# A change to a kernel

A Trainium2 kernel in raw Bass. Each change is traced through the code before it is run; then its result is given, and at the end why.

## The inputs

From the reference program:

~~~python
kernel_name = 'mk_lm_tower_d1_tok_ids1024_r4_34e422'
~~~

The reference program's inputs, by name, type and shape:

~~~text
x: int32 [16, 128]
L0_tok_level_emb: float32 [32, 256]
L0_attn_Wq: float32 [256, 256]
L0_attn_bq: float32 [256]
L0_attn_Wk: float32 [256, 64]
L0_attn_bk: float32 [64]
L0_attn_Wv: float32 [256, 64]
L0_attn_bv: float32 [64]
L0_attn_Wo: float32 [256, 256]
L0_attn_bo: float32 [256]
L0_ffn_W1: float32 [1024, 256]
L0_ffn_b1: float32 [1024]
L0_ffn_W2: float32 [256, 1024]
L0_ffn_b2: float32 [256]
~~~

## The kernel

This version passes the check below. Parts that the changes do not touch are left out, as marked.

~~~python
from contextlib import ExitStack
import concourse.bass as bass
from concourse import mybir
F32 = mybir.dt.float32
F32R = mybir.dt.float32r
BF16 = mybir.dt.bfloat16
I32 = mybir.dt.int32
ALU = mybir.AluOpType
ACT = mybir.ActivationFunctionType
AX_X = mybir.AxisListType.X
P = 128
OPEN_TOKENS = (40, 91, 123)
CLOSE_TOKENS = (41, 93, 125)
EMB_SCALE = 0.15
EPS = 1e-5
ABSENT = -1e30
def level_tower(nc, x, emb, Wq, bq, Wk, bk, Wv, bv, Wo, bo, W1, b1, W2, b2, out):
    B, S = x.shape
    L, D = emb.shape
    KVD = Wk.shape[1]
    HD = 16
    KV = KVD // HD
    G = D // HD // KV
    F = W1.shape[0]
    KC = D // P
    FC = F // P
    BG = P // L
    NG = B // BG
    HALF = NG // 2
    H2 = G // 2
    GB = BG * KV
    RH = HALF * P
    VW = KVD + KV
# ... lines 34 to 36 left out
    with ctx:
        def sb(name, shape, dt=F32):
            return ctx.enter_context(nc.sbuf_tensor(name, shape, dt))
        def sem(name):
            return ctx.enter_context(nc.semaphore(name))
        pswt = [ctx.enter_context(nc.psum_tensor(f"pswt{i}", [P, 512], F32)) for i in range(2)]
        psmisc = [ctx.enter_context(nc.psum_tensor(f"psmisc{i}", [P, 512], F32)) for i in range(2)]
        psg = [ctx.enter_context(nc.psum_tensor(f"psg{i}", [P, 512], F32)) for i in range(NG)]
# ... lines 45 to 55 stand in the diff
        bo_bc = sb("bo_bc", [P, D])
        b2_bc = sb("b2_bc", [P, D])
        b1c = sb("b1c", [P, FC])
        w1 = sb("w1", [P, FC, D])
# ... lines 60 to 66 stand in the diff
        bm = sb("bm", [P, BG])
        km = sb("km", [P, KV])
        pidx = sb("pidx", [P, 1], I32)
        pint = sb("pint", [P, 3], I32)
# ... lines 71 to 80 stand in the diff
        oh = sb("oh", [P, NG, S], F32R)
        cnt = sb("cnt", [P, NG])
        neg = sb("neg", [P, NG], BF16)
# ... lines 84 to 92 stand in the diff
        rs1 = sb("rs1", [P, 1])
        xn1 = sb("xn1", [P, D])
        xT1 = sb("xT1", [P, KC, P])
        qs = sb("qs", [P, P], F32R)
        ktm = sb("ktm", [P, P])
# ... lines 98 to 103 stand in the diff
        ms = sb("ms", [64, NG, P], F32R)
        et = sb("et", [P, NG, BG, P])
        rec = sb("rec", [P, NG, GB])
# ... lines 107 to 112 left out
        ve2 = sb("ve2", [P, NG])
        rs2 = sb("rs2", [P, NG])
        xn2 = sb("xn2", [P, NG, D])
# ... lines 116 to 125 stand in the diff
        hr = sb("hr", [P, NHB, RH])
        hh = sb("hh", [P, NHB, RH], F32R)
# ... lines 128 to 132 left out
        d_tok, d_emb, d_wq, d_wk, d_wv, d_bq, d_bk, d_bv = (sem("d_" + n) for n in "tok emb wq wk wv bq bk bv".split())
        d_bo, d_b1, d_b2 = (sem("d_" + n) for n in "bo b1 b2".split())
        d_w1 = [sem(f"d_w1_{i}") for i in range(2)]
        d_w2 = [sem(f"d_w2_{i}") for i in range(2)]
        d_wo = [sem(f"d_wo_{i}") for i in range(4)]
        d_out = sem("d_out")
        c_ones = sem("c_ones")
        c_iota = sem("c_iota")
        c_misc = sem("c_misc")
        c_pnum = sem("c_pnum")
        c_ident = sem("c_ident")
        c_sel = sem("c_sel")
        c_bm = sem("c_bm")
# ... lines 146 to 152 stand in the diff
        v_cnt = sem("v_cnt")
        v_neg = sem("v_neg")
# ... lines 155 to 163 stand in the diff
        g_rs1 = sem("g_rs1")
        v_xn1 = sem("v_xn1")
        p_xT1 = sem("p_xT1")
        a_xT1 = sem("a_xT1")
        p_k = sem("p_k")
        p_q = sem("p_q")
        p_v = sem("p_v")
        v_ktm = sem("v_ktm")
        v_khi = sem("v_khi")
        v_klo = sem("v_klo")
# ... lines 174 to 182 stand in the diff
        p_mt = sem("p_mt")
        a_ms = sem("a_ms")
# ... lines 185 to 187 left out
        a_exp = sem("a_exp")
# ... lines 189 to 199 left out
        g_rs2 = sem("g_rs2")
        v_xn2 = sem("v_xn2")
# ... lines 202 to 209 stand in the diff
        p_wt = sem("p_wt")
        a_wt = sem("a_wt")
        p_f1 = sem("p_f1")
        a_hr = sem("a_hr")
# ... lines 214 to 224 left out
        w1_rows = W1.rearrange("(p j) d -> p j d", j=FC)
        w2_rows = W2.rearrange("(c p) f -> p c f", p=P)
        wo_rows = Wo.rearrange("(k a e d) n -> a e k d n", k=KV, a=2, e=H2)
# ... lines 228 to 238 stand in the diff
            for i in range(2):
                sp.dma_start(w2[:, i, :], w2_rows[:, i, :]).then_inc(d_w2[i], 16)
# ... lines 241 to 251 left out
        def _(pool):
            nc.gpsimd.memset(sc0[:], 0.0).then_inc(c_scan, 1)
            nc.gpsimd.memset(sc1[:], 0.0).then_inc(c_scan, 1)
            pool.wait_ge(c_scan, 2)
# ... lines 256 to 279 stand in the diff
                nc.gpsimd.tensor_tensor(rs2[:, g:g + 1], ve2[:, g:g + 1], mhalf[:], ALU.pow).then_inc(g_rs2, 1)
# ... lines 281 to 307 stand in the diff
                j = 2 * (u % 4)
                if u < 4:
                    nc.scalar.activation(w1T[:, j:j + 2, :, :].rearrange("p j k f -> p (j k f)"), src, ACT.Copy).then_inc(a_wt, 1)
                else:
                    nc.scalar.activation(w2T[:, j:j + 2, :].rearrange("p j d -> p (j d)"), src, ACT.Copy).then_inc(a_wt, 1)
            def max_out(g):
                act.wait_ge(p_mt, g + 1)
# ... lines 315 to 325 stand in the diff
                for a in range(2):
                    dst = cT[64 * a:64 * a + 64, g].rearrange("p e b l -> p b e l")
                    nc.scalar.activation(dst, src[:, a], ACT.Copy).then_inc(a_cT, 1)
            def x_hi(g):
                act.wait_ge(p_xT2, g + 1)
                nc.scalar.activation(xhi[:, :, g, :], psg[g][:, 0:KC * P].rearrange("p (k n) -> p k n", k=KC),
                                     ACT.Copy).then_inc(a_xhi, 1)
            def hidden(h, j):
                n = h * FC + j
                act.wait_ge(p_f1, n + 1)
                if n == 0:
                    act.wait_ge(d_b1, 16)
                if n >= NHB:
                    act.wait_ge(v_hl, n - NHB + 1)
                nc.scalar.activation(hr[:, n % NHB, :], pswt[n % 2][:, 0:RH], ACT.Relu, bias=b1c[:, j:j + 1]).then_inc(a_hr, 1)
            def result(g):
                for b in range(2):
# ... lines 343 to 380 stand in the diff
            hidden(1, 4)
            hidden(1, 5)
            result(1)
            hidden(1, 6)
            hidden(1, 7)
            result(2)
            result(3)
# ... lines 388 to 484 stand in the diff
                    dve.wait_ge(c_misc, 2)
                V.tensor_reduce(mx[:, g, :], psg[g][:, :].rearrange("p (n l) -> p n l", l=L), AX_X, ALU.max).then_inc(v_mx, 1)
                dve.wait_ge(v_mx, g + 1)
                V.tensor_copy(mxr[:, g, 0:GB], mx[:, g, :]).then_inc(v_mhi, 1)
                dve.wait_ge(v_mhi, g + 1)
                V.tensor_tensor(mxr[:, g, 32:32 + GB], mx[:, g, :], mxr[:, g, 0:GB].bitcast(F32), ALU.subtract).then_inc(v_mlo, 1)
            def normalise(g):
                dve.wait_ge(p_ctx, g + 1)
                src = psg[g][:, 0:BG * VW].rearrange("p (b v) -> p b v", b=BG)
                V.reciprocal(rec[:, g, :].rearrange("p (b k) -> p b k", b=BG), src[:, :, KVD:VW]).then_inc(v_rec, 1)
                dve.wait_ge(v_rec, g + 1)
                V.tensor_tensor(cn[:, g, :].rearrange("p (b k d) -> p b k d", b=BG, k=KV),
# ... lines 497 to 506 stand in the diff
                dve.wait_ge(v_st2, g + 1)
                V.bn_aggr(mv2[:, g, :], st2[:, g, :]).then_inc(v_mv2, 1)
                dve.wait_ge(v_mv2, g + 1)
                V.tensor_scalar(ve2[:, g:g + 1], mv2[:, g, 1:2], EPS, None, ALU.add).then_inc(v_ve2, 1)
            def norm_rows(g):
                dve.wait_ge(g_rs2, g + 1)
                V.tensor_scalar(xn2[:, g, :], hq[:, g, :], mv2[:, g, 0:1], rs2[:, g:g + 1], ALU.subtract, ALU.mult).then_inc(v_xn2, 1)
# ... lines 514 to 517 left out
            def hidden_split(h, j):
                n = h * FC + j
                dve.wait_ge(a_hr, n + 1)
                if n >= NHB:
                    dve.wait_ge(p_f2, n - NHB + 1)
                V.tensor_copy(hh[:, n % NHB, :], hr[:, n % NHB, :]).then_inc(v_hh, 1)
                dve.wait_ge(v_hh, n + 1)
                V.tensor_tensor(hl[:, n % NHB, :], hr[:, n % NHB, :], hh[:, n % NHB, :].bitcast(F32), ALU.subtract).then_inc(v_hl, 1)
            def final_rows(g):
# ... lines 527 to 535 left out
                V.tensor_tensor(flo[:, g, :], fin[:, g, :], fhi[:, g, :].bitcast(F32), ALU.subtract).then_inc(v_flo, 1)
            def result(g):
                for b in range(2, BG):
                    dve.wait_ge(p_out, g * BG + b + 1)
                    ins = V.tensor_copy(osb[:, g, b, :], psg[b][:, 0:D])
# ... lines 541 to 585 stand in the diff
            for j in range(1, 4):
                hidden_split(1, j)
            result(0)
            hidden_split(1, 4)
            hidden_split(1, 5)
            result(1)
# ... lines 592 to 605 stand in the diff
            pe.wait_ge(v_lev, 1)
# ... lines 607 to 647 stand in the diff
                   identb[:].rearrange("p (b l) -> p b l", b=BG).unsqueeze(2).to_broadcast([P, BG, KV, L]),
                   start=False, stop=True).then_inc(p_s, 1)
            def max_t(g):
# ... lines 651 to 659 stand in the diff
                rhs = qs[:].unsqueeze(1).to_broadcast([P, BG, P])
                mm(psg[g][:, :], khi[:], rhs, start=True, stop=False)
                mm(psg[g][:, :], klo[:], rhs, start=False, stop=True)
                pe.wait_ge(a_ms, g + 1)
                pe.wait_ge(c_sel, 2)
                for b in range(BG):
                    ins = mm(psg[g][:, b * P:(b + 1) * P], sel4[:, b * P:(b + 1) * P], ms[:, g, :], start=False, stop=True,
# ... lines 667 to 676 stand in the diff
                for b in range(BG):
                    ins = nc.tensor.transpose(psg[g][0:64, b * P:(b + 1) * P], cn[:, g, b * KVD:(b + 1) * KVD], identf[:])
                ins.then_inc(p_cT, 1)
            def out_proj(g):
                pe.wait_ge(a_cT, 2 * (g + 1))
                if g == 0:
                    for i in range(4):
                        pe.wait_ge(d_wo[i], 16)
                for e in range(H2):
                    ins = mm(psg[g][:, 0:D], cT[:, g, e].rearrange("p b l -> p (b l)"), wo[:, e, :], start=(e == 0), stop=(e == H2 - 1))
                ins.then_inc(p_wo, 1)
            def rows_t(g):
                pe.wait_ge(v_xn2, g + 1)
                for k in range(KC):
# ... lines 691 to 725 stand in the diff
                if n >= 2:
                    pe.wait_ge(a_hr, n - 1)
                for m, part in enumerate((xhi, xlo)):
                    for k in range(KC):
                        ins = mm(pswt[n % 2][:, 0:RH], w1T[:, j, k, :], part[:, k, HALF * h:HALF * (h + 1), :].rearrange("p g n -> p (g n)"),
                                 start=(m == 0 and k == 0), stop=(m == 1 and k == KC - 1))
                ins.then_inc(p_f1, 1)
            def ffn2(h, j):
                n = h * FC + j
                pe.wait_ge(v_hl, n + 1)
# ... lines 736 to 742 stand in the diff
                    for m, part in enumerate((hh, hl)):
                        ins = mm(psmisc[r][:, 0:D], part[:, n % NHB, r * P:(r + 1) * P], w2T[:, j, :],
                                 start=(j == 0 and m == 0), stop=(j == FC - 1 and m == 1))
# ... lines 746 to 748 left out
            def spread(g):
                pe.wait_ge(v_flo, g + 1)
                if g == 0:
                    pe.wait_ge(v_xlo, NG)
                for b in range(BG):
                    if g > 0:
                        pe.wait_ge((a_out, v_out)[b // 2], g)
# ... lines 756 to 823 stand in the diff
_INS = ["x", "L0_tok_level_emb", "L0_attn_Wq", "L0_attn_bq", "L0_attn_Wk", "L0_attn_bk", "L0_attn_Wv", "L0_attn_bv",
# ... lines 825 to 841 left out
~~~

## The check

Each version is built for the chip and then run in the instruction-level simulator with its race detector on. The run must end, and the outputs must be finite and agree with the reference within bounds. A version can fail by a data race, a semaphore race, a deadlock, NaN or inf, wrong values, a read of memory that it has not written, or a refusal by the build. The simulator fills memory that was never written with NaN and refuses most reads of bytes that still belong to an earlier tile.

## Change 1, to the kernel above

~~~diff
--- before.py
+++ after.py
@@ -45,11 +45,11 @@
         tok = sb("tok", [B, S], I32)
         emb4 = sb("emb4", [P, D])
         wq = sb("wq", [P, KC, D])
-        wqh = sb("wqh", [P, KC, G, 2, KVD])
+        wqh = sb("wqh", [P, KC, G, KVD])
         wk = sb("wk", [P, KC, 2, KVD])
         wv = sb("wv", [P, KC, KVD])
         brow = sb("brow", [1, D])
-        bqr = sb("bqr", [1, G, 2, KVD])
+        bqr = sb("bqr", [1, G, KVD])
         bkr = sb("bkr", [1, 2, KVD])
         bvr = sb("bvr", [1, KVD])
         wo = sb("wo", [P, H2, D])
@@ -60,7 +60,6 @@
         w2 = sb("w2", [P, KC, F])
         identf = sb("identf", [P, P])
         identb = sb("identb", [P, P], BF16)
-        nidentb = sb("nidentb", [P, P], BF16)
         ones = sb("ones", [P, P])
         sel4 = sb("sel4", [64, 512], F32R)
         selb = sb("selb", [B, 512], BF16)
@@ -71,10 +70,12 @@
         pnum = sb("pnum", [P, 3])
         ridx = sb("ridx", [P, P], I32)
         rmod = sb("rmod", [P, P], I32)
-        jdx = sb("jdx", [P, 512], I32)
+        jdx = sb("jdx", [P, GB], I32)
+        warm = sb("warm", [P, 512], BF16)
+        tiny = sb("tiny", [1, 2])
         rep = sb("rep", [P, P], BF16)
         mhalf = sb("mhalf", [P, 1])
-        cmp = sb("cmp", [B, 5, S])
+        cmp = sb("cmp", [B, 7, S])
         sc0 = sb("sc0", [B, 2 * S])
         sc1 = sb("sc1", [B, 2 * S])
         lev = sb("lev", [B, 2 * S], BF16)
@@ -84,9 +85,6 @@
         cb = sb("cb", [P, NG, BG], BF16)
         cpos = sb("cpos", [P, B])
         cabs = sb("cabs", [P, B])
-        lnc0 = sb("lnc0", [P, B])
-        lnc = sb("lnc", [P, B])
-        h0 = sb("h0", [P, D])
         st1 = sb("st1", [P, 6])
         mv1 = sb("mv1", [P, 2])
         ve1 = sb("ve1", [P, 1])
@@ -98,6 +96,7 @@
         khi = sb("khi", [P, P], F32R)
         klo = sb("klo", [P, P], F32R)
         vo = sb("vo", [P, VW])
+        voc = sb("voc", [P, B, VW])
         eb = sb("eb", [P, D])
         mx = sb("mx", [P, NG, GB])
         mxr = sb("mxr", [P, NG, 64], F32R)
@@ -116,10 +115,10 @@
         xhi = sb("xhi", [P, KC, NG, P], F32R)
         xlo = sb("xlo", [P, KC, NG, P], F32R)
         asum = sb("asum", [P, 4])
-        ascr = sb("ascr", [P, 1024])
-        thr = sb("thr", [P, 4])
-        tpos = sb("tpos", [P, 2, 2048], BF16)
-        tneg = sb("tneg", [P, 2, 2048], BF16)
+        thr = sb("thr", [P, 2])
+        aw = sb("aw", [P, 2, 2048])
+        sg = sb("sg", [P, 2, 2048], BF16)
+        tern = sb("tern", [P, 2, 2048], BF16)
         w1T = sb("w1T", [P, FC, KC, P], F32R)
         w2T = sb("w2T", [P, FC, D], F32R)
         NHB = 3
@@ -146,7 +145,11 @@
         c_mod = sem("c_mod")
         c_rep = sem("c_rep")
         c_scan = sem("c_scan")
-        v_delta = sem("v_delta")
+        v_warm = sem("v_warm")
+        a_table = sem("a_table")
+        v_cmp = sem("v_cmp")
+        v_pair = sem("v_pair")
+        v_sum = sem("v_sum")
         v_lev = sem("v_lev")
         p_lev = sem("p_lev")
         v_oh = sem("v_oh")
@@ -155,9 +158,6 @@
         v_cb = sem("v_cb")
         p_cnt = sem("p_cnt")
         v_cpos = sem("v_cpos")
-        a_ln = sem("a_ln")
-        v_lnc = sem("v_lnc")
-        v_h0 = sem("v_h0")
         v_st1 = sem("v_st1")
         v_mv1 = sem("v_mv1")
         v_ve1 = sem("v_ve1")
@@ -174,9 +174,9 @@
         v_qhi = sem("v_qhi")
         v_qs = sem("v_qs")
         v_vo = sem("v_vo")
-        g_eb = sem("g_eb")
-        g_bqr = sem("g_bqr")
-        g_wqh = sem("g_wqh")
+        v_eb = sem("v_eb")
+        g_voc = sem("g_voc")
+        a_bqr = sem("a_bqr")
         a_wqh = sem("a_wqh")
         p_s = sem("p_s")
         v_mx = sem("v_mx")
@@ -202,8 +202,8 @@
         p_xT2 = sem("p_xT2")
         a_xhi = sem("a_xhi")
         v_xlo = sem("v_xlo")
-        v_abs = sem("v_abs")
         a_abs = sem("a_abs")
+        a_sgn = sem("a_sgn")
         p_gam = [sem(f"p_gam{i}") for i in range(2)]
         v_thr = sem("v_thr")
         v_tern = sem("v_tern")
@@ -228,11 +228,7 @@
         @block.sync
         def _(sp):
             sp.dma_start(tok[:], x).then_inc(d_tok, 16)
-            sp.dma_start(emb4[:], emb.unsqueeze(0).to_broadcast([BG, L, D])).then_inc(d_emb, 16)
-            for r in range(2):
-                sp.dma_start(wk[:, :, r, :], Wk.rearrange("(c p) n -> p c n", p=P)).then_inc(d_wk, 16)
             sp.dma_start(wq[:], Wq.rearrange("(c p) n -> p c n", p=P)).then_inc(d_wq, 16)
-            sp.dma_start(wv[:], Wv.rearrange("(c p) n -> p c n", p=P)).then_inc(d_wv, 16)
             for i in range(2):
                 c = slice(i * FC // 2, (i + 1) * FC // 2)
                 sp.dma_start(w1[:, c, :], w1_rows[:, c, :]).then_inc(d_w1[i], 16)
@@ -256,24 +252,25 @@
             nc.gpsimd.memset(sc1[:].rearrange("b (s e) -> b s e", e=2)[:, :, 0:1], float(1 - L)).then_inc(c_scan, 1)
             nc.gpsimd.iota(pidx[:], pattern=[[0, 1]], base=0, channel_multiplier=1).then_inc(c_iota, 1)
             nc.gpsimd.iota(ridx[:], pattern=[[-1, P]], base=P, channel_multiplier=1).then_inc(c_iota, 1)
-            nc.gpsimd.iota(jdx[:], pattern=[[1, GB], [0, L]], base=0, channel_multiplier=0).then_inc(c_iota, 1)
+            nc.gpsimd.iota(jdx[:], pattern=[[1, GB]], base=0, channel_multiplier=0).then_inc(c_iota, 1)
+            nc.gpsimd.memset(mhalf[:], -0.5).then_inc(c_misc, 1)
             nc.gpsimd.memset(ones[:], 1.0).then_inc(c_ones, 1)
-            nc.gpsimd.memset(mhalf[:], -0.5).then_inc(c_misc, 1)
+            for a in range(2):
+                for e in range(H2):
+                    pool.dma_start(wo[64 * a:64 * a + 64, e, :], wo_rows[a, e]).then_inc(d_wo[2 * a + e], 16)
             nc.gpsimd.memset(mxr[:].bitcast(F32), 0.0).then_inc(c_misc, 1)
-            pool.wait_ge(d_bq, 16)
-            for r in range(2):
-                nc.gpsimd.tensor_copy(bqr[0:1, :, r, :].rearrange("p h (k d) -> p h k d", k=KV),
-                                      brow[:].rearrange("p (k h d) -> p h k d", k=KV, h=G)).then_inc(g_bqr, 1)
-            pool.wait_ge(d_wq, 16)
-            for r in range(2):
-                nc.gpsimd.tensor_copy(wqh[:, 0, :, r, :].rearrange("p h (k d) -> p h k d", k=KV),
-                    wq[:, 0, :].rearrange("p (k h d) -> p h k d", k=KV, h=G)).then_inc(g_wqh, 1)
             pool.wait_ge(v_ve1, 1)
             pool.wait_ge(c_misc, 2)
             nc.gpsimd.tensor_tensor(rs1[:], ve1[:], mhalf[:], ALU.pow).then_inc(g_rs1, 1)
-            pool.wait_ge(v_h0, 1)
-            pool.wait_ge(d_bo, 16)
-            nc.gpsimd.tensor_tensor(eb[:], h0[:], bo_bc[:], ALU.add).then_inc(g_eb, 1)
+            pool.dma_start(bo_bc[:], bo.unsqueeze(0).to_broadcast([P, D])).then_inc(d_bo, 16)
+            pool.dma_start(b1c[:], b1.rearrange("(p j) -> p j", j=FC)).then_inc(d_b1, 16)
+            pool.dma_start(b2_bc[:], b2.unsqueeze(0).to_broadcast([P, D])).then_inc(d_b2, 16)
+            pool.wait_ge(v_vo, 2)
+            pool.wait_ge(v_cpos, 2)
+            for g in range(NG):
+                bs = slice(g * BG, (g + 1) * BG)
+                nc.gpsimd.tensor_tensor(voc[:, bs, :], vo[:].unsqueeze(1).to_broadcast([P, BG, VW]),
+                                        cpos[:, bs].unsqueeze(2).to_broadcast([P, BG, VW]), ALU.mult).then_inc(g_voc, 1)
             pool.wait_ge(d_b2, 16)
             for g in range(NG):
                 pool.wait_ge(v_ve2, g + 1)
@@ -281,27 +278,32 @@
                 nc.gpsimd.tensor_tensor(hb[:, g, :], hq[:, g, :], b2_bc[:], ALU.add).then_inc(g_hb, 1)
         @block.scalar
         def _(act):
+            act.dma_start(emb4[:], emb.unsqueeze(0).to_broadcast([BG, L, D])).then_inc(d_emb, 16)
+            for r in range(2):
+                act.dma_start(wk[:, :, r, :], Wk.rearrange("(c p) n -> p c n", p=P)).then_inc(d_wk, 16)
+            act.dma_start(brow[:], bq.unsqueeze(0)).then_inc(d_bq, 16)
             act.dma_start(bkr[:], bk.unsqueeze(0).unsqueeze(0).to_broadcast([1, 2, KVD])).then_inc(d_bk, 16)
-            act.dma_start(brow[:], bq.unsqueeze(0)).then_inc(d_bq, 16)
+            act.dma_start(wv[:], Wv.rearrange("(c p) n -> p c n", p=P)).then_inc(d_wv, 16)
             act.dma_start(bvr[:], bv.unsqueeze(0)).then_inc(d_bv, 16)
-            act.dma_start(bo_bc[:], bo.unsqueeze(0).to_broadcast([P, D])).then_inc(d_bo, 16)
-            for a in range(2):
-                for e in range(H2):
-                    act.dma_start(wo[64 * a:64 * a + 64, e, :], wo_rows[a, e]).then_inc(d_wo[2 * a + e], 16)
-            act.dma_start(b1c[:], b1.rearrange("(p j) -> p j", j=FC)).then_inc(d_b1, 16)
-            act.dma_start(b2_bc[:], b2.unsqueeze(0).to_broadcast([P, D])).then_inc(d_b2, 16)
+            act.wait_ge(v_warm, 2)
+            nc.scalar.activation(tiny[0:1, 1:2], tiny[0:1, 0:1], ACT.Exp).then_inc(a_table, 1)
+            act.wait_ge(d_bq, 16)
+            nc.scalar.activation(bqr[:].rearrange("p h (k d) -> p h k d", k=KV), brow[:].rearrange("p (k h d) -> p h k d", k=KV, h=G),
+                                 ACT.Copy).then_inc(a_bqr, 1)
             act.wait_ge(d_wq, 16)
-            for r in range(2):
-                nc.scalar.activation(wqh[:, 1, :, r, :].rearrange("p h (k d) -> p h k d", k=KV),
-                    wq[:, 1, :].rearrange("p (k h d) -> p h k d", k=KV, h=G), ACT.Copy).then_inc(a_wqh, 1)
+            for k in range(KC):
+                nc.scalar.activation(wqh[:, k].rearrange("p h (k d) -> p h k d", k=KV),
+                                     wq[:, k, :].rearrange("p (k h d) -> p h k d", k=KV, h=G), ACT.Copy).then_inc(a_wqh, 1)
             act.wait_ge(p_xT1, 1)
             nc.scalar.activation(xT1[:], psmisc[0][:, 0:KC * P].rearrange("p (k n) -> p k n", k=KC), ACT.Copy).then_inc(a_xT1, 1)
-            def abs_sum(w, i):
-                src = w1[:, FC // 2:, :].rearrange("p j d -> p (j d)") if w == 0 else w2[:, 1, :]
-                act.wait_ge((d_w1, d_w2)[w][1], 16)
-                if w:
-                    act.wait_ge(a_abs, 1)
-                nc.scalar.activation(ascr[:], src, ACT.Abs, accum_out=asum[:, 2 * w + 1:2 * w + 2]).then_inc(a_abs, 1)
+            def halves(w, i):
+                return w1[:, i * FC // 2:(i + 1) * FC // 2, :].rearrange("p j d -> p (j d)") if w == 0 else w2[:, i, :]
+            def magnitudes(w, i):
+                act.wait_ge((d_w1, d_w2)[w][i], 16)
+                nc.scalar.activation(aw[:, w, i * 1024:(i + 1) * 1024], halves(w, i), ACT.Abs,
+                                     accum_out=asum[:, 2 * w + i:2 * w + i + 1]).then_inc(a_abs, 1)
+            def signs(w, i):
+                nc.scalar.activation(sg[:, w, i * 1024:(i + 1) * 1024], halves(w, i), ACT.Sign).then_inc(a_sgn, 1)
             def weights_out(u):
                 act.wait_ge(p_wt, u + 1)
                 src = pswt[u % 2][:, :]
@@ -315,11 +317,12 @@
                 nc.scalar.activation(ms[:, g, :], psmisc[g % 2][0:64, 0:P], ACT.Copy).then_inc(a_ms, 1)
             def exps(g):
                 act.wait_ge(p_et, g + 1)
-                act.wait_ge(v_lnc, 1)
+                if g == 0:
+                    act.wait_ge(v_cpos, 2)
                 for b in range(BG):
                     n = g * BG + b
                     nc.scalar.activation(et[:, g, b, :], psg[g][:, b * P:(b + 1) * P], ACT.Exp,
-                                         bias=lnc[:, n:n + 1]).then_inc(a_exp, 1)
+                                         bias=cabs[:, n:n + 1]).then_inc(a_exp, 1)
             def ctx_out(g):
                 act.wait_ge(p_cT, g + 1)
                 src = psg[g][0:64, :].rearrange("p (b a e l) -> p a b e l", b=BG, a=2, e=H2)
@@ -343,38 +346,40 @@
                     act.wait_ge(p_out, g * BG + b + 1)
                     ins = nc.scalar.activation(osb[:, g, b, :], psg[b][:, 0:D], ACT.Copy)
                 ins.then_inc(a_out, 1)
-            act.wait_ge(v_cpos, 1)
-            nc.scalar.activation(lnc0[:], cpos[:], ACT.Ln).then_inc(a_ln, 1)
-            abs_sum(0, 0)
-            abs_sum(1, 0)
+            for i in range(2):
+                magnitudes(0, i)
+            for i in range(2):
+                signs(0, i)
             max_out(0)
+            magnitudes(1, 0)
             max_out(1)
             exps(0)
+            max_out(2)
             exps(1)
-            for u in range(4):
-                weights_out(u)
+            max_out(3)
+            magnitudes(1, 1)
+            exps(2)
             ctx_out(0)
+            exps(3)
             ctx_out(1)
+            weights_out(0)
+            weights_out(1)
+            ctx_out(2)
             x_hi(0)
+            weights_out(2)
+            weights_out(3)
+            ctx_out(3)
             x_hi(1)
+            signs(1, 0)
+            signs(1, 1)
+            x_hi(2)
+            x_hi(3)
+            hidden(0, 0)
+            hidden(0, 1)
             for u in range(4, 8):
                 weights_out(u)
-            hidden(0, 0)
-            max_out(2)
-            max_out(3)
-            hidden(0, 1)
-            exps(2)
-            hidden(0, 2)
-            exps(3)
-            hidden(0, 3)
-            hidden(0, 4)
-            ctx_out(2)
-            ctx_out(3)
-            hidden(0, 5)
-            hidden(0, 6)
-            x_hi(2)
-            x_hi(3)
-            hidden(0, 7)
+            for j in range(2, FC):
+                hidden(0, j)
             for j in range(4):
                 hidden(1, j)
             result(0)
@@ -388,97 +393,88 @@
         @block.vector
         def _(dve):
             V = nc.vector
+            V.memset(warm[:], 0.0).then_inc(v_warm, 1)
+            V.memset(tiny[:], 0.0).then_inc(v_warm, 1)
             dve.wait_ge(c_iota, 1)
             V.tensor_scalar(pint[:, 0:1], pidx[:], L - 1, None, ALU.bitwise_and).then_inc(c_mod, 1)
             V.tensor_scalar(pint[:, 1:2], pidx[:], 4, KV - 1, ALU.logical_shift_right, ALU.bitwise_and).then_inc(c_mod, 1)
             V.tensor_scalar(pint[:, 2:3], pidx[:], 5, None, ALU.logical_shift_right).then_inc(c_mod, 1)
             dve.wait_ge(c_iota, 2)
             V.tensor_scalar(identf[:], ridx[:], float(P), None, ALU.is_equal).then_inc(c_ident, 1)
-            V.tensor_scalar(identb[:], ridx[:], float(P), None, ALU.is_equal).then_inc(c_ident, 1)
-            V.tensor_scalar(nidentb[:], ridx[:], float(P), -1.0, ALU.is_equal, ALU.mult).then_inc(c_ident, 1)
-            V.tensor_scalar(rmod[:], ridx[:], L - 1, None, ALU.bitwise_and).then_inc(c_mod, 1)
-            dve.wait_ge(c_mod, 4)
+            dve.wait_ge(c_mod, 3)
             V.tensor_copy(pnum[:], pint[:]).then_inc(c_pnum, 1)
-            V.tensor_scalar(rep[:], rmod[:], 0.0, None, ALU.is_equal).then_inc(c_rep, 1)
-            dve.wait_ge(c_pnum, 1)
-            dve.wait_ge(c_iota, 3)
-            heads = jdx[:].rearrange("p (n l) -> p n l", l=L)[:, 0:KV, 0]
-            V.tensor_scalar(selb[:], jdx[0:B, :], pnum[0:B, 0:1], None, ALU.is_equal).then_inc(c_sel, 1)
-            V.tensor_scalar(sel4[:], jdx[0:64, :], pnum[0:64, 0:1], -1.0, ALU.is_equal, ALU.mult).then_inc(c_sel, 1)
-            V.tensor_scalar(km[:], heads, pnum[:, 1:2], None, ALU.is_equal).then_inc(c_bm, 1)
-            V.tensor_scalar(bm[:], heads, pnum[:, 2:3], None, ALU.is_equal).then_inc(c_bm, 1)
-            steps = [0]
-            def link(ins):
-                steps[0] += 1
-                ins.then_inc(v_delta, 1)
-                dve.wait_ge(v_delta, steps[0])
             dve.wait_ge(d_tok, 16)
-            link(V.tensor_scalar(cmp[:, 0, :], tok[:], float(OPEN_TOKENS[0]), None, ALU.is_equal))
-            link(V.scalar_tensor_tensor(cmp[:, 1, :], tok[:], float(OPEN_TOKENS[1]), cmp[:, 0, :], ALU.is_equal, ALU.add))
-            link(V.scalar_tensor_tensor(cmp[:, 2, :], tok[:], float(OPEN_TOKENS[2]), cmp[:, 1, :], ALU.is_equal, ALU.add))
-            link(V.scalar_tensor_tensor(cmp[:, 3, :], tok[:], float(CLOSE_TOKENS[0]), cmp[:, 2, :], ALU.is_equal, ALU.subtract))
-            link(V.scalar_tensor_tensor(cmp[:, 4, :], tok[:], float(CLOSE_TOKENS[1]), cmp[:, 3, :], ALU.is_equal, ALU.add))
+            for i, t in enumerate(OPEN_TOKENS):
+                V.tensor_scalar(cmp[:, i, :], tok[:], float(t), None, ALU.is_equal).then_inc(v_cmp, 1)
+            for i, t in enumerate(CLOSE_TOKENS):
+                dve.wait_ge(v_cmp, i + 1)
+                V.scalar_tensor_tensor(cmp[:, 3 + i, :], tok[:], float(t), cmp[:, i, :], ALU.is_equal, ALU.subtract).then_inc(v_pair, 1)
+            dve.wait_ge(v_pair, 2)
+            V.tensor_tensor(cmp[:, 6, :], cmp[:, 3, :], cmp[:, 4, :], ALU.add).then_inc(v_sum, 1)
+            dve.wait_ge(d_emb, 16)
+            V.bn_stats(st1[:], emb4[:]).then_inc(v_st1, 1)
+            dve.wait_ge(v_pair, 3)
+            dve.wait_ge(v_sum, 1)
             dve.wait_ge(c_scan, 3)
-            link(V.scalar_tensor_tensor(sc0[:].rearrange("b (s e) -> b s e", e=2)[:, :, 0], tok[:], float(CLOSE_TOKENS[2]),
-                                        cmp[:, 4, :], ALU.is_equal, ALU.add))
-            V.tensor_tensor_scan(lev[:], sc0[:], sc1[:], 0.0, ALU.subtract, ALU.max).then_inc(v_lev, 1)
-            dve.wait_ge(d_emb, 16)
-            V.tensor_scalar(h0[:], emb4[:], EMB_SCALE, None, ALU.mult).then_inc(v_h0, 1)
-            dve.wait_ge(v_h0, 1)
-            V.bn_stats(st1[:], h0[:]).then_inc(v_st1, 1)
+            V.tensor_tensor(sc0[:].rearrange("b (s e) -> b s e", e=2)[:, :, 0], cmp[:, 6, :], cmp[:, 5, :], ALU.add).then_inc(v_sum, 1)
             dve.wait_ge(v_st1, 1)
             V.bn_aggr(mv1[:], st1[:]).then_inc(v_mv1, 1)
             dve.wait_ge(v_mv1, 1)
-            V.tensor_scalar(ve1[:], mv1[:, 1:2], EPS, None, ALU.add).then_inc(v_ve1, 1)
+            V.tensor_scalar(ve1[:], mv1[:, 1:2], EPS / EMB_SCALE ** 2, None, ALU.add).then_inc(v_ve1, 1)
+            dve.wait_ge(v_sum, 2)
+            V.tensor_tensor_scan(lev[:], sc0[:], sc1[:], 0.0, ALU.subtract, ALU.max).then_inc(v_lev, 1)
+            dve.wait_ge(c_pnum, 1)
+            dve.wait_ge(c_iota, 3)
+            V.tensor_scalar(selb[:].rearrange("p (n l) -> p n l", l=L), jdx[0:B, :].unsqueeze(2).to_broadcast([B, GB, L]),
+                            pnum[0:B, 0:1], None, ALU.is_equal).then_inc(c_sel, 1)
             dve.wait_ge(g_rs1, 1)
-            V.tensor_scalar(xn1[:], h0[:], mv1[:, 0:1], rs1[:, 0:1], ALU.subtract, ALU.mult).then_inc(v_xn1, 1)
-            dve.wait_ge(p_lev, 1)
-            V.tensor_scalar(oh[:].rearrange("p g s -> p (g s)"), psmisc[1][:, :], pnum[:, 0:1], None, ALU.is_equal).then_inc(v_oh, 1)
-            dve.wait_ge(v_oh, 1)
-            V.tensor_reduce(cnt[:], oh[:].bitcast(F32), AX_X, ALU.add).then_inc(v_cnt, 1)
-            dve.wait_ge(v_cnt, 1)
-            V.tensor_scalar(neg[:], cnt[:], 0.5, ABSENT, ALU.is_lt, ALU.mult).then_inc(v_neg, 1)
+            V.tensor_scalar(xn1[:], emb4[:], mv1[:, 0:1], rs1[:, 0:1], ALU.subtract, ALU.mult).then_inc(v_xn1, 1)
+            V.tensor_scalar(km[:], jdx[:, 0:KV], pnum[:, 1:2], None, ALU.is_equal).then_inc(c_bm, 1)
+            V.tensor_scalar(bm[:], jdx[:, 0:KV], pnum[:, 2:3], None, ALU.is_equal).then_inc(c_bm, 1)
+            V.tensor_scalar(identb[:], ridx[:], float(P), None, ALU.is_equal).then_inc(c_ident, 1)
+            V.tensor_scalar(rmod[:], ridx[:], L - 1, None, ALU.bitwise_and).then_inc(c_mod, 1)
+            dve.wait_ge(c_mod, 4)
+            V.tensor_scalar(rep[:], rmod[:], 0.0, None, ALU.is_equal).then_inc(c_rep, 1)
+            V.tensor_scalar(sel4[:].rearrange("p (n l) -> p n l", l=L), jdx[0:64, :].unsqueeze(2).to_broadcast([64, GB, L]),
+                            pnum[0:64, 0:1], -1.0, ALU.is_equal, ALU.mult).then_inc(c_sel, 1)
             dve.wait_ge(c_bm, 2)
-            V.tensor_tensor(cb[:], cnt[:].unsqueeze(2).to_broadcast([P, NG, BG]),
-                            bm[:].unsqueeze(1).to_broadcast([P, NG, BG]), ALU.mult).then_inc(v_cb, 1)
             dve.wait_ge(p_k, 1)
             V.scalar_tensor_tensor(ktm[:].rearrange("p (k l) -> p k l", k=KV),
                                    psmisc[1][:, 0:L].unsqueeze(1).to_broadcast([P, KV, L]), SCALE,
                                    km[:].unsqueeze(2).to_broadcast([P, KV, L]), ALU.mult, ALU.mult).then_inc(v_ktm, 1)
             dve.wait_ge(v_ktm, 1)
             V.tensor_copy(khi[:], ktm[:]).then_inc(v_khi, 1)
+            dve.wait_ge(p_lev, 1)
+            V.tensor_scalar(oh[:].rearrange("p g s -> p (g s)"), pswt[0][:, :], pnum[:, 0:1], None, ALU.is_equal).then_inc(v_oh, 1)
             dve.wait_ge(v_khi, 1)
             V.tensor_tensor(klo[:], ktm[:], khi[:].bitcast(F32), ALU.subtract).then_inc(v_klo, 1)
             dve.wait_ge(p_q, 1)
-            V.tensor_copy(qs[:], psmisc[1][:, P:2 * P]).then_inc(v_qhi, 1)
+            V.tensor_copy(qs[0:64, :], psg[3][0:64, 0:P]).then_inc(v_qhi, 1)
+            dve.wait_ge(v_oh, 1)
+            V.tensor_reduce(cnt[:], oh[:].bitcast(F32), AX_X, ALU.add).then_inc(v_cnt, 1)
             dve.wait_ge(v_qhi, 1)
-            V.tensor_tensor(qs[64:P, :], psmisc[1][64:P, P:2 * P], qs[64:P, :].bitcast(F32), ALU.subtract).then_inc(v_qs, 1)
+            V.tensor_tensor(qs[64:P, :], psg[3][0:64, 0:P], qs[0:64, :].bitcast(F32), ALU.subtract).then_inc(v_qs, 1)
+            dve.wait_ge(v_cnt, 1)
+            V.tensor_scalar(neg[:], cnt[:], 0.5, ABSENT, ALU.is_lt, ALU.mult).then_inc(v_neg, 1)
+            V.tensor_tensor(cb[:], cnt[:].unsqueeze(2).to_broadcast([P, NG, BG]),
+                            bm[:].unsqueeze(1).to_broadcast([P, NG, BG]), ALU.mult).then_inc(v_cb, 1)
             dve.wait_ge(p_v, 1)
             V.tensor_tensor(vo[:, 0:KVD].rearrange("p (k d) -> p k d", k=KV),
-                            psmisc[1][:, 2 * P:2 * P + KVD].rearrange("p (k d) -> p k d", k=KV),
+                            psg[2][:, 0:KVD].rearrange("p (k d) -> p k d", k=KV),
                             bm[:].unsqueeze(2).to_broadcast([P, KV, HD]), ALU.mult).then_inc(v_vo, 1)
             V.tensor_copy(vo[:, KVD:VW], bm[:]).then_inc(v_vo, 1)
             dve.wait_ge(p_cnt, 1)
-            V.tensor_scalar(cpos[:], psmisc[0][:, 0:B], 1.0, None, ALU.max).then_inc(v_cpos, 1)
-            V.tensor_scalar(cabs[:], psmisc[0][:, 0:B], 0.5, ABSENT, ALU.is_lt, ALU.mult).then_inc(v_cpos, 1)
-            def abs_sum(w):
-                src = w1[:, 0:FC // 2, :].rearrange("p j d -> p (j d)") if w == 0 else w2[:, 0, :]
-                dve.wait_ge((d_w1, d_w2)[w][0], 16)
-                V.tensor_reduce(asum[:, 2 * w:2 * w + 1], src, AX_X, ALU.add, apply_absolute_value=True).then_inc(v_abs, 1)
-            def thresholds(w):
+            V.tensor_copy(cpos[:], pswt[1][:, 0:B]).then_inc(v_cpos, 1)
+            V.tensor_scalar(cabs[:], pswt[1][:, 0:B], 0.5, ABSENT, ALU.is_lt, ALU.mult).then_inc(v_cpos, 1)
+            def threshold(w):
                 dve.wait_ge(p_gam[w], 1)
-                for i, s in enumerate((1.0, -1.0)):
-                    V.tensor_scalar(thr[:, 2 * w + i:2 * w + i + 1], psmisc[w][:, 500:501], s * 0.5 / (D * F), s * 0.5 * EPS,
-                                    ALU.mult, ALU.add).then_inc(v_thr, 1)
+                V.tensor_scalar(thr[:, w:w + 1], (pswt[1], psmisc[1])[w][:, 500:501], 0.5 / (D * F), 0.5 * EPS,
+                                ALU.mult, ALU.add).then_inc(v_thr, 1)
             def ternary(w, q):
-                if q == 0:
-                    dve.wait_ge(v_thr, 2 * w + 2)
-                flat = w1[:].rearrange("p j d -> p (j d)") if w == 0 else w2[:].rearrange("p c f -> p (c f)")
-                if q == 0:
-                    dve.wait_ge((d_w1, d_w2)[w][1], 16)
+                dve.wait_ge(v_thr, w + 1)
+                dve.wait_ge(a_sgn, 2 * w + q // 2 + 1)
                 c = slice(512 * q, 512 * q + 512)
-                V.tensor_scalar(tpos[:, w, c], flat[:, c], thr[:, 2 * w:2 * w + 1], None, ALU.is_gt).then_inc(v_tern, 1)
-                V.tensor_scalar(tneg[:, w, c], flat[:, c], thr[:, 2 * w + 1:2 * w + 2], None, ALU.is_lt).then_inc(v_tern, 1)
+                V.scalar_tensor_tensor(tern[:, w, c], aw[:, w, c], thr[:, w:w + 1], sg[:, w, c], ALU.is_gt, ALU.mult).then_inc(v_tern, 1)
             def maxima(g):
                 dve.wait_ge(p_s, g + 1)
                 if g == 0:
@@ -497,10 +493,13 @@
                                 src[:, :, 0:KVD].rearrange("p b (k d) -> p b k d", k=KV),
                                 rec[:, g, :].rearrange("p (b k) -> p b k", b=BG).unsqueeze(3).to_broadcast([P, BG, KV, HD]),
                                 ALU.mult).then_inc(v_cn, 1)
+            def table_bias():
+                dve.wait_ge(d_bo, 16)
+                V.scalar_tensor_tensor(eb[:], emb4[:], EMB_SCALE, bo_bc[:], ALU.mult, ALU.add).then_inc(v_eb, 1)
             def residual_stats(g):
                 dve.wait_ge(p_wo, g + 1)
                 if g == 0:
-                    dve.wait_ge(g_eb, 1)
+                    dve.wait_ge(v_eb, 1)
                 V.tensor_tensor(hq[:, g, :], psg[g][:, 0:D], eb[:], ALU.add).then_inc(v_hq, 1)
                 dve.wait_ge(v_hq, g + 1)
                 V.bn_stats(st2[:, g, :], hq[:, g, :]).then_inc(v_st2, 1)
@@ -541,45 +540,37 @@
                 ins.then_inc(v_out, 1)
             maxima(0)
             maxima(1)
-            dve.wait_ge(a_ln, 1)
-            dve.wait_ge(v_cpos, 2)
-            V.tensor_tensor(lnc[:], lnc0[:], cabs[:], ALU.add).then_inc(v_lnc, 1)
-            abs_sum(0)
-            thresholds(0)
-            for q in range(2):
-                ternary(0, q)
-            normalise(0)
-            normalise(1)
-            for q in range(2, 4):
-                ternary(0, q)
-            residual_stats(0)
-            residual_stats(1)
-            norm_rows(0)
-            norm_rows(1)
             maxima(2)
             maxima(3)
-            abs_sum(1)
+            threshold(0)
+            table_bias()
+            ternary(0, 0)
+            normalise(0)
+            ternary(0, 1)
+            normalise(1)
+            ternary(0, 2)
+            normalise(2)
+            residual_stats(0)
+            ternary(0, 3)
+            norm_rows(0)
+            residual_stats(1)
+            normalise(3)
+            norm_rows(1)
+            threshold(1)
+            residual_stats(2)
             x_lo(0)
             x_lo(1)
-            thresholds(1)
-            for q in range(4):
-                ternary(1, q)
-            hidden_split(0, 0)
-            hidden_split(0, 1)
-            hidden_split(0, 2)
-            normalise(2)
-            hidden_split(0, 3)
-            normalise(3)
-            hidden_split(0, 4)
-            residual_stats(2)
+            norm_rows(2)
             residual_stats(3)
-            hidden_split(0, 5)
-            norm_rows(2)
             norm_rows(3)
-            hidden_split(0, 6)
+            ternary(1, 0)
+            ternary(1, 1)
             x_lo(2)
             x_lo(3)
-            hidden_split(0, 7)
+            ternary(1, 2)
+            ternary(1, 3)
+            for j in range(FC):
+                hidden_split(0, j)
             hidden_split(1, 0)
             final_rows(0)
             final_rows(1)
@@ -592,14 +583,28 @@
             hidden_split(1, 6)
             hidden_split(1, 7)
             final_rows(2)
+            result(2)
             final_rows(3)
-            result(2)
             result(3)
         @block.tensor
         def _(pe):
             mm = nc.tensor.matmul
+            def warm_up(n):
+                for _ in range(n):
+                    mm(psg[0][:, :], warm[:, 0:P], warm[:], start=True, stop=True)
+            pe.wait_ge(v_warm, 1)
+            warm_up(11)
+            pe.wait_ge(c_ones, 1)
+            pe.wait_ge(d_bk, 16)
+            mm(psmisc[1][:, 0:L], bkr[:].rearrange("p r n -> p (r n)"), ones[0:1, 0:L], start=True, stop=False)
+            pe.wait_ge(a_bqr, 1)
+            for h in range(G):
+                mm(psg[3][0:64, h * L:(h + 1) * L], bqr[:, h], ones[0:1, 0:L], start=(h == 0), stop=False, skip_group_check=True)
+            pe.wait_ge(d_bv, 16)
+            mm(psg[2][:, 0:KVD], ones[0:1, :], bvr[:], start=True, stop=False)
+            warm_up(2)
             pe.wait_ge(v_xn1, 1)
-            pe.wait_ge(c_ident, 3)
+            pe.wait_ge(c_ident, 1)
             for k in range(KC):
                 ins = nc.tensor.transpose(psmisc[0][:, k * P:(k + 1) * P], xn1[:, k * P:(k + 1) * P], identf[:])
             ins.then_inc(p_xT1, 1)
@@ -607,41 +612,34 @@
             pe.wait_ge(c_sel, 1)
             levels = lev[:].rearrange("b (s e) -> b s e", e=2)[:, :, 1]
             for g in range(NG):
-                ins = mm(psmisc[1][:, g * S:(g + 1) * S], selb[:, g * P:(g + 1) * P], levels, start=True, stop=True)
+                ins = mm(pswt[0][:, g * S:(g + 1) * S], selb[:, g * P:(g + 1) * P], levels, start=True, stop=True)
             ins.then_inc(p_lev, 1)
-            pe.wait_ge(v_oh, 1)
             pe.wait_ge(a_xT1, 1)
-            pe.wait_ge(c_ones, 1)
             pe.wait_ge(d_wk, 32)
-            pe.wait_ge(d_bk, 16)
             for k in range(KC):
-                mm(psmisc[1][:, 0:L], wk[:, k].rearrange("p r n -> p (r n)"), xT1[:, k, 0:L], start=(k == 0), stop=False)
-            mm(psmisc[1][:, 0:L], bkr[:].rearrange("p r n -> p (r n)"), ones[0:1, 0:L], start=False, stop=True).then_inc(p_k, 1)
-            pe.wait_ge(g_wqh, 2)
-            pe.wait_ge(a_wqh, 2)
-            pe.wait_ge(g_bqr, 2)
-            pe.wait_ge(v_ktm, 1)
+                ins = mm(psmisc[1][:, 0:L], wk[:, k].rearrange("p r n -> p (r n)"), xT1[:, k, 0:L], start=False, stop=(k == KC - 1))
+            ins.then_inc(p_k, 1)
+            pe.wait_ge(a_wqh, KC)
             for h in range(G):
-                dst = psmisc[1][:, P + h * L:P + (h + 1) * L]
                 for k in range(KC):
-                    mm(dst, wqh[:, k, h].rearrange("p r n -> p (r n)"), xT1[:, k, 0:L], start=(k == 0), stop=False)
-                ins = mm(dst, bqr[:, h].rearrange("p r n -> p (r n)"), ones[0:1, 0:L], start=False, stop=True)
+                    ins = mm(psg[3][0:64, h * L:(h + 1) * L], wqh[:, k, h], xT1[:, k, 0:L], start=False, stop=(k == KC - 1),
+                             skip_group_check=True)
             ins.then_inc(p_q, 1)
             pe.wait_ge(d_wv, 16)
-            pe.wait_ge(d_bv, 16)
-            pe.wait_ge(v_qs, 1)
-            dst = psmisc[1][:, 2 * P:2 * P + KVD]
             for k in range(KC):
-                mm(dst, xT1[:, k, :], wv[:, k, :], start=(k == 0), stop=False)
-            mm(dst, ones[0:1, :], bvr[:], start=False, stop=True).then_inc(p_v, 1)
+                ins = mm(psg[2][:, 0:KVD], xT1[:, k, :], wv[:, k, :], start=False, stop=(k == KC - 1))
+            ins.then_inc(p_v, 1)
             pe.wait_ge(v_cb, 1)
             pe.wait_ge(c_rep, 1)
-            mm(psmisc[0][:, 0:B], rep[:], cb[:].rearrange("p g b -> p (g b)"), start=True, stop=True).then_inc(p_cnt, 1)
+            mm(pswt[1][:, 0:B], rep[:], cb[:].rearrange("p g b -> p (g b)"), start=True, stop=True).then_inc(p_cnt, 1)
             def scores(g):
                 if g == 0:
                     pe.wait_ge(v_qs, 1)
                     pe.wait_ge(v_klo, 1)
                     pe.wait_ge(v_neg, 1)
+                    pe.wait_ge(c_ident, 2)
+                if g == 2:
+                    pe.wait_ge(v_vo, 1)
                 mm(psg[g][:, :], qs[:], khi[:].unsqueeze(1).to_broadcast([P, BG, P]), start=True, stop=False)
                 mm(psg[g][:, :], qs[:], klo[:].unsqueeze(1).to_broadcast([P, BG, P]), start=False, stop=False)
                 mm(psg[g][:, :], neg[:, g:g + 1].to_broadcast([P, P]),
@@ -651,9 +649,6 @@
                 pe.wait_ge(v_mlo, g + 1)
                 if g >= 2:
                     pe.wait_ge(a_ms, g - 1)
-                else:
-                    pe.wait_ge(v_cpos, 2)
-                    pe.wait_ge(v_vo, 1)
                 nc.tensor.transpose(psmisc[g % 2][0:64, 0:P], mxr[:, g, :].bitcast(F32),
                                     identf[:]).then_inc(p_mt, 1)
             def exponents(g):
@@ -667,10 +662,10 @@
                              skip_group_check=True)
                 ins.then_inc(p_et, 1)
             def context(g):
-                pe.wait_ge(v_vo, 2)
+                pe.wait_ge(g_voc, g + 1)
                 pe.wait_ge(a_exp, BG * (g + 1))
                 for b in range(BG):
-                    ins = mm(psg[g][:, b * VW:(b + 1) * VW], et[:, g, b, :], vo[:], start=True, stop=True)
+                    ins = mm(psg[g][:, b * VW:(b + 1) * VW], et[:, g, b, :], voc[:, g * BG + b, :], start=True, stop=True)
                 ins.then_inc(p_ctx, 1)
             def context_t(g):
                 pe.wait_ge(v_cn, g + 1)
@@ -691,35 +686,33 @@
                     ins = nc.tensor.transpose(psg[g][:, k * P:(k + 1) * P], xn2[:, g, k * P:(k + 1) * P], identf[:])
                 ins.then_inc(p_xT2, 1)
             def abs_total(w):
-                pe.wait_ge(v_abs, w + 1)
-                pe.wait_ge(a_abs, w + 1)
+                pe.wait_ge(a_abs, 2 * (w + 1))
                 if w == 0:
-                    pe.wait_ge(a_ms, 1)
+                    pe.wait_ge(v_cpos, 2)
+                else:
+                    pe.wait_ge(a_ms, 4)
                 for i in range(2):
-                    ins = mm(psmisc[w][:, 500:501], ones[:], asum[:, 2 * w + i:2 * w + i + 1], start=(i == 0), stop=(i == 1))
+                    ins = mm((pswt[1], psmisc[1])[w][:, 500:501], ones[:], asum[:, 2 * w + i:2 * w + i + 1], start=(i == 0), stop=(i == 1))
                 ins.then_inc(p_gam[w], 1)
             def weights_t(u):
                 w, i = divmod(u, 4)
-                if w == 0:
-                    pe.wait_ge(v_tern, 2 * (i + 1))
-                else:
-                    pe.wait_ge(v_tern, 16)
+                pe.wait_ge(v_tern, i + 1 if w == 0 else 8)
                 if u >= 2:
                     pe.wait_ge(a_wt, u - 1)
                 for jj in range(2):
                     for k in range(KC):
                         j = 2 * i + jj
-                        dst = pswt[u % 2][:, (jj * KC + k) * P:(jj * KC + k + 1) * P]
-                        for n, (t, idn) in enumerate(((tpos, identb), (tneg, nidentb))):
-                            if w == 0:
-                                src = t[:, 0, j * D + k * P:j * D + (k + 1) * P]
-                            else:
-                                src = t[:, 1, k * F:(k + 1) * F].rearrange("p (f j) -> p j f", j=FC)[:, j]
-                            ins = mm(dst, src, idn[:], start=(n == 0), stop=(n == 1))
+                        if w == 0:
+                            src = tern[:, 0, j * D + k * P:j * D + (k + 1) * P]
+                        else:
+                            src = tern[:, 1, k * F:(k + 1) * F].rearrange("p (f j) -> p j f", j=FC)[:, j]
+                        ins = mm(pswt[u % 2][:, (jj * KC + k) * P:(jj * KC + k + 1) * P], src, identb[:], start=True, stop=True)
                 ins.then_inc(p_wt, 1)
             def ffn1(h, j):
                 n = h * FC + j
-                if n == 0:
+                if n < 2:
+                    pe.wait_ge(a_wt, 4)
+                elif n == 2:
                     pe.wait_ge(a_wt, 8)
                 if j == 0:
                     pe.wait_ge(v_xlo, HALF * (h + 1))
@@ -736,7 +729,8 @@
                 if j == 0:
                     if h == 0:
                         pe.wait_ge(a_ms, 4)
-                        pe.wait_ge(v_thr, 4)
+                        pe.wait_ge(v_thr, 2)
+                        pe.wait_ge(a_wt, 8)
                     else:
                         pe.wait_ge(v_fin, 2)
                 for r in range(HALF):
@@ -756,68 +750,65 @@
                     q = slice(L * b, L * (b + 1))
                     mm(psg[b][:, 0:D], oh[q, g, :], fhi[q, g, :], start=True, stop=False)
                     mm(psg[b][:, 0:D], oh[q, g, :], flo[q, g, :], start=False, stop=True).then_inc(p_out, 1)
-            for g in range(NG):
-                scores(g)
+            scores(0)
+            scores(1)
+            scores(2)
             max_t(0)
+            scores(3)
             max_t(1)
             exponents(0)
+            max_t(2)
             exponents(1)
+            max_t(3)
+            exponents(2)
             context(0)
+            exponents(3)
+            abs_total(0)
             context(1)
-            abs_total(0)
-            for u in range(2):
-                weights_t(u)
             context_t(0)
+            context(2)
             context_t(1)
-            for u in range(2, 4):
-                weights_t(u)
             out_proj(0)
+            weights_t(0)
+            weights_t(1)
+            context_t(2)
+            context(3)
             out_proj(1)
+            weights_t(2)
+            rows_t(0)
+            context_t(3)
+            weights_t(3)
+            out_proj(2)
             abs_total(1)
-            rows_t(0)
             rows_t(1)
+            out_proj(3)
+            rows_t(2)
+            rows_t(3)
+            ffn1(0, 0)
+            ffn1(0, 1)
             for u in range(4, 8):
                 weights_t(u)
-            ffn1(0, 0)
-            max_t(2)
-            max_t(3)
-            ffn1(0, 1)
-            exponents(2)
-            exponents(3)
-            ffn2(0, 0)
             ffn1(0, 2)
-            context(2)
-            ffn2(0, 1)
-            ffn1(0, 3)
-            context(3)
-            ffn2(0, 2)
-            ffn1(0, 4)
-            context_t(2)
-            context_t(3)
-            ffn2(0, 3)
-            ffn1(0, 5)
-            out_proj(2)
-            out_proj(3)
-            ffn2(0, 4)
-            ffn1(0, 6)
-            ffn2(0, 5)
-            rows_t(2)
-            rows_t(3)
-            ffn1(0, 7)
-            ffn2(0, 6)
+            for j in range(3, FC):
+                ffn2(0, j - 3)
+                ffn1(0, j)
+            ffn2(0, FC - 3)
+            ffn2(0, FC - 2)
             ffn1(1, 0)
-            ffn2(0, 7)
-            for j in range(1, 4):
+            ffn2(0, FC - 1)
+            ffn1(1, 1)
+            for j in range(2, 4):
                 ffn1(1, j)
-                ffn2(1, j - 1)
+                ffn2(1, j - 2)
             spread(0)
             for j in range(4, 6):
                 ffn1(1, j)
-                ffn2(1, j - 1)
+                ffn2(1, j - 2)
             spread(1)
             for j in range(6, FC):
                 ffn1(1, j)
-                ffn2(1, j - 1)
+                ffn2(1, j - 2)
+            ffn2(1, FC - 2)
             ffn2(1, FC - 1)
             spread(2)
             spread(3)
~~~

### Trace

**Step 1. The hunks in order.**
- Buffers: `wqh` and `bqr` lose the doubled axis. `nidentb`, `lnc0`, `lnc`, `h0`, `ascr`, `tpos`, `tneg` go. `warm`, `tiny`, `voc`, `aw`, `sg`, `tern` come. `jdx` shrinks to GB columns, `cmp` grows to 7 planes, `thr` shrinks to 2 columns.
- Semaphores: `v_delta`, `a_ln`, `v_lnc`, `v_h0`, `g_*` and `v_abs` go; `v_warm`, `a_table`, `v_cmp`, `v_pair`, `v_sum`, `v_eb`, `g_voc`, `a_bqr`, `a_sgn` come.
- Sync, Pool, ACT: loads move between queues. Pool builds `voc`. ACT makes `wqh`, `aw`, `sg`.
- ACT order: four attention groups first; `hidden(0, 0)` and `hidden(0, 1)` now stand before `weights_out(4..7)`.
- DVE: setup reordered, one ternary op per quarter, new main order.
- PE: warm-up, biases first, q in `psg[3]`, v in `psg[2]`, levels in `pswt[0]`, counts in `pswt[1]`; `ffn1(0, 0)` and `ffn1(0, 1)` now stand before `weights_t(4..7)`.

**Step 2. Sizes.** The drawn shapes give D=256, L=32, BG=4, KV=4, G=4, FC=8, NG=4, GB=16, S=128, B=16. Per partition, `aw` adds 16384 bytes, `voc` 4352 and `warm` 1024; `sg` and `tern` replace `tpos` and `tneg`; `ascr`, half of `wqh`, `jdx` and `h0` give back about 9 KiB. Net growth is near 12 KiB, and the printed buffers sum well below the limit.

**Step 3. Is the level delta still right?** `cmp[:, 3 + i]` is (tok == close_i) − open_i, after `v_cmp` i+1. Plane 6 sums planes 3 and 4 after `v_pair` 2, and `sc0` gets 6 + 5 after `v_pair` 3 and `v_sum` 1. That is closes minus opens, as before. The scan waits for `v_sum` 2.

**Step 4. Layer norm without `h0`.** Statistics of the unscaled table with `EPS / EMB_SCALE ** 2` give the same normalised rows. `eb` applies `EMB_SCALE` and waits for `d_bo`, issued by Pool after `rs1`. No wait on a removed semaphore remains in the printed lines.

**Step 5. The open PSUM groups.** In `psg[3]` only h=0 has `start=True`; the Trainium skill's PSUM page says this clears the bank's bits over the written quadrants, so h=1..3 overwrite clear columns and the later products add. `psmisc[1]` and `psg[2]` hold one bias each. The transposes use `psmisc[0]` and the second warm-up uses `psg[0]`: different banks. `scores(0)` restarts `psg[0]`; `scores(2)` waits for `v_vo` 1; `v_qs` covers the q read before `scores(3)`. The sums hold.

**Step 6. q hi and lo.** `qs[0:64]` is the rounded q, and `qs[64:P]` is the remainder from one PSUM and one SBUF input, both starting at partition 0, after `v_qhi`. K stays doubled over 128 rows, so the product is complete.

**Step 7. Counts and bias.** `cabs` is −1e30 for an absent level, else 0. `voc` multiplies value and denominator rows by the count on the partition where ln(count) was added before. The exps wait for `v_cpos` 2, and context waits for `g_voc` g+1. The values agree with the old form; GpSimd touches SBUF only.

**Step 8. Ternary.** `a_abs` reaches 2 after both w1 halves and 4 after both w2 halves. `ternary(w, q)` waits for `v_thr` w+1 and `a_sgn` 2w+q//2+1: 1 at (0,0), 2 at (0,3), 4 at (1,3). (|w| > thr)·sign equals the old difference. One `v_tern` per quarter gives 4 for w1 and 8 in all, matching `i + 1 if w == 0 else 8`.

**Step 9. `pswt` in the early phase.** `scores(0)` waits for `v_neg`, which follows `v_cnt` and `v_oh`, so the level read of `pswt[0]` is over. `abs_total(0)` waits for `v_cpos` 2 before `pswt[1]`. `weights_t(0)` waits for `v_tern` 1, which follows `v_thr` 1, hence the threshold read. Both banks are free for u=0 and u=1.

**Step 10. Can the queues block each other?** `context_t(0)` needs `v_cn` 1; DVE first needs `p_gam[0]`, from `abs_total(0)` earlier on PE. `context(2)` needs `a_exp` 12, ahead of `ctx_out(0)` on ACT. `rows_t(0)` needs `norm_rows(0)`, which needs `p_wo` 1. `context_t(3)` needs `normalise(3)`, after `residual_stats(1)`, after `out_proj(1)`. `abs_total(1)` needs `a_abs` 4, issued before `exps(2)`. `rows_t(2)` needs `x_lo(1)`, `x_hi(1)`, `rows_t(1)`. No cycle.

**Step 11. `pswt` where ffn1 and the w2 transposes interleave.** PE now runs `ffn1(0, 0)`, `ffn1(0, 1)`, `weights_t(4)` to `weights_t(7)`, `ffn1(0, 2)`.
- `ffn1(0, 0)`, n=0: waits `a_wt` 4 and `v_xlo` 2, writes `pswt[0][:, 0:RH]` with RH=256, increments `p_f1` to 1.
- `ffn1(0, 1)`, n=1: writes `pswt[1]`, `p_f1` 2.
- `hidden(0, 0)` on ACT: waits `p_f1` 1, reads `pswt[n % 2][:, 0:RH]`, that is `pswt[0]`, increments `a_hr` to 1.
- `weights_t(4)`: w=1, i=0. It waits `v_tern` 8 and `a_wt` u−1=3, then writes `pswt[0]` columns 0 to 511.

Does either wait imply `a_hr` 1? `a_wt` 3 was exceeded already, since `ffn1(0, 0)` waited for 4. `v_tern` 8 comes from `ternary(1, 3)` on DVE, which follows `a_sgn` 4 from `signs(1, 1)`, `v_thr` 2, and `x_lo(3)` in program order. The body of `x_lo` is left out; what it needs is `x_hi(3)`. On ACT, `signs(1, 1)` and `x_hi(3)` both precede `hidden(0, 0)`, and DVE's `hidden_split(0, 0)`, the first consumer of `a_hr`, stands after `ternary(1, 3)`. So nothing on this path shows that the read of `pswt[0]` has ended.

The old order had all eight transposes drained (`a_wt` 8) before n=0, so `a_wt` sufficed as the bank's release. Now the bank's last reader is `hidden`, signalled by `a_hr`, and `weights_t` never waits on it. This is an unordered write after read: TensorE may overwrite `pswt[0]` while ScalarE reads it, or before. The PSUM page calls simultaneous access to one bank and quadrant a collision.

**Step 12. The neighbours.** `weights_t(5)` waits `a_wt` 4 and writes `pswt[1]`, equally unordered with `hidden(0, 1)`. `weights_t(6)` waits `a_wt` 5, which `weights_out(4)` raises after both hiddens on ACT; that one is ordered. `ffn1(0, 2)` waits `a_wt` 8 and `a_hr` 1, also ordered.

**Step 13. The tail.** `ffn2` lags by up to three with NHB=3. n=3 on ACT waits `v_hl` 1, already due; n=9 in `ffn1` waits `a_hr` 8, which needs `v_hl` 5. `result(2)` before `final_rows(3)` needs `spread(2)` only, which does not need `v_flo` 4. No hang.

**Step 14. Weighing.** Arithmetic, operands and queue progress all hold up. The one fault is the missing order between `hidden(0, 0)`, `hidden(0, 1)` and `weights_t(4)`, `weights_t(5)` on `pswt[0]` and `pswt[1]`. Wrong values would need an unlucky schedule, whereas a detector that goes by ordering reports the pair whatever the timing. The expected first failure is a data race on a PSUM bank.

Verdict before the run: it fails with a data race (chance of passing: 6 in 100).

### Result

The version failed with a data race.

~~~text
PsumBankConflict: PSUM bank conflict (core 0): PE WRITE(pswt0) and the earlier Activation READ(pswt0) both use PSUM bank 0, partitions 0-31, and nothing orders them: the earlier instruction is Activation instruction #57 and engine PE is only synchronized with Activation instructions through #56.
Prior Instruction I-205 : ACT Activation wait:S[d_b1]>=16 out=[dt.float32@hr_set:[[768, 128], [1, 256]]] in=[dt.float32@pswt0_set:[[512, 128], [1, 256]], dt.float32@b1c_set:[[8, 128], [1, 1]], 1, 0] func=ActivationFunctionType.Relu  update:S[a_hr]++1
Current Instruction I-815 :  PE Matmult wait:S[a_wt]>=3 out=[dt.float32@pswt0_set:[[512, 128], [1, 128]]] in=[dt.bfloat16@identb_set:[[128, 128], [1, 128]], dt.bfloat16@tern_set+2048:[[4096, 128], [8, 128]]] start_tensor_calc=True stop_tensor_calc=True tile_size=(128, 128) tile_position=(0, 0) 
~~~

## Trying a fix

Step 11 found this fault: I-205, Activation #57, is its `hidden(0, 0)` reading `pswt0`, and I-815, waiting `a_wt` 3, is in `weights_t(4)`. A repair must order u=4 and u=5 after `a_hr` 1 and 2, covering Step 12's twin on `pswt[1]` without moving any call.

~~~diff
--- before.py
+++ after.py
@@ -700,4 +700,6 @@
                 if u >= 2:
                     pe.wait_ge(a_wt, u - 1)
+                if u in (4, 5):
+                    pe.wait_ge(a_hr, u - 3)
                 for jj in range(2):
                     for k in range(KC):
~~~

The waits put `weights_t(4)` and `weights_t(5)` after the reads of their banks. Neither can block: both `ffn1` calls precede them on PE, and both `hidden` calls precede `weights_out(4)` on ACT. Later increments of `a_hr` follow the counted ones on the same engine. No memory is added. A pass is likely; the remaining risk is a fault in the FFN tail or in left-out lines that the stop at I-815 hid. Chance of passing: 88 in 100.

The patched version passed the check.

The run confirms that both waits close the race without blocking; it was not run on a chip. The wait at u=5 had no run of its own, but the code shows its need. The patch cures the fault: each added wait holds its transpose group until the `hidden` read of its own bank has ended. It gives up only the unordered overlap, and `weights_t(6)` and `weights_t(7)` need no mending. The kept `a_wt` 3 and 4 are implied already.

## Why change 1 failed

The rule that decides the case comes from the PSUM page of the Trainium skill: TensorE must not write a bank × quadrant while ScalarE accesses it, so something has to order the two.

Before the change, `ffn1` at n=0 waited for `a_wt` 8, so all eight transposes had been read out before any `hidden` used the banks.

A chip could give wrong results: the PSUM page reports wrong read data and an error on overlap, and an early write would replace the FFN sums.

The trace in hindsight. Step 11 decided it: it named the pair, the bank and the two waits that order nothing here. Step 1's list is too broad: of the `g_*` semaphores only `g_eb`, `g_bqr` and `g_wqh` go, while `g_rs1` and `g_rs2` stay.

Step 11 left the body of `x_lo` open. The message settles that doubt: with the seven DMAs counted, `x_hi(3)` is the 56th printed Activation instruction, so the synchronization through #56 likely comes by `x_hi(3)` and `x_lo(3)` and stops one short of the read.

Step 2 asserted its total without a sum; that the version was built shows that the buffers fit. Step 12's second pair is not named by the message but is the same fault; the patched version closes it with `a_hr` 2. Step 13's claim of no hang is supported by the patched version, which keeps that order and ran to the end.

To carry over. When the accesses to a shared PSUM bank are reordered, check that any two of them by different engines in one quadrant are still ordered, by a wait or by a chain of waits. A wait on the bank's former reader need not order a writer after its newest one.
